# A change to a kernel

A Trainium2 kernel in Tile for eight cores. Each change is traced through the code before it is run; then its result is given, and at the end why.

## The inputs

From the reference program:

~~~python
kernel_name = 'mk_vit_tower_d1_tok_img768_r4_48a25b'
~~~

The reference program's inputs, by name, type and shape, before any split over the cores:

~~~text
x: bfloat16 [64, 3, 96, 96]
L0_tok_conv_w: bfloat16 [192, 3, 16, 16]
L0_tok_conv_b: bfloat16 [192]
L0_tok_pos_table: bfloat16 [1024, 192]
L0_attn_Wq: bfloat16 [192, 192]
L0_attn_Wk: bfloat16 [192, 192]
L0_attn_bk: bfloat16 [192]
L0_attn_Wv: bfloat16 [192, 192]
L0_attn_bv: bfloat16 [192]
L0_attn_gq: bfloat16 [192]
L0_attn_gk: bfloat16 [192]
L0_attn_Wo: bfloat16 [192, 192]
L0_attn_bo: bfloat16 [192]
L0_ffn_Ws: bfloat16 [192, 9]
L0_ffn_bs: bfloat16 [9]
L0_ffn_W1: bfloat16 [9, 192, 768]
L0_ffn_b1: bfloat16 [9, 768]
L0_ffn_W2: bfloat16 [9, 768, 192]
L0_ffn_b2: bfloat16 [9, 192]
~~~

## The kernel

This version passes the check below.

~~~python
import numpy as np
import concourse.bass as bass
import concourse.tile as tile
from concourse import mybir
from concourse.masks import make_identity
BF = mybir.dt.bfloat16
F32 = mybir.dt.float32
I16 = mybir.dt.int16
I32 = mybir.dt.int32
ACT = mybir.ActivationFunctionType
ALU = mybir.AluOpType
AX = mybir.AxisListType
NE = 9
C = 64
NB = 12
NS = NB * C
def input_shard_spec():
    return {"x": (("core_a", "core_b", "hbm"), None, None, None)}
def _pos_rows():
    b = np.arange(1.0 / 32, 1.0, 1.0 / 32, dtype=np.float32)
    f = np.arange(0.0, 1.0 - 1e-06, 1.0 / 6, dtype=np.float32)
    r = np.searchsorted(b, f, side="right")
    return [int(v) for v in r]
def kernel(tc, ins, outs):
    nc = tc.nc
    out = outs[0][:]
    ins = {k: v[:] for k, v in ins.items()}
    V, S, G, T = nc.vector, nc.scalar, nc.gpsimd, nc.tensor
    x = ins["x"]
    pr = _pos_rows()
    with (
        tc.sbuf_pool(name="const", bufs=1) as cp,
        tc.sbuf_pool(name="work", bufs=1) as wp,
        tc.psum_pool(name="ps", bufs=6) as pp,
    ):
        def bank(dt=F32):
            return pp.tile([128, 512 if dt == F32 else 1024], dt, tag="b", name="bank")
        with tc.manual_schedule(engines={mybir.EngineType.PE, mybir.EngineType.Activation, mybir.EngineType.DVE, mybir.EngineType.Pool}):
            ident = cp.tile([128, 128], BF, name="ident")
            make_identity(nc, ident[:])
            ones = cp.tile([96, 128], BF, name="ones")
            V.memset(ones[:], 1.0)
            eps = cp.tile([128, 1], F32, name="eps")
            V.memset(eps[:], 1e-5)
            zer = cp.tile([128, 256], BF, name="zer")
            V.memset(zer[:], 0.0)
            hb = [pp.tile([128, 512], F32, tag="h%d" % i, name="hb", bufs=1) for i in range(2)]
            def warm(n, first=False):
                for i in range(n):
                    T.matmul(hb[1][:, 256:512], zer[:, 0:128], zer[:], start=(first and i == 0), stop=False, skip_group_check=True)
            X = wp.tile([96, 3, 8, 96], BF, name="X")
            for c in range(3):
                (nc.scalar if c == 1 else nc.sync).dma_start(
                    out=X[:, c].rearrange("g p w -> g (p w)"),
                    in_=x[:, c].rearrange("b (g p) w -> g b (p w)", p=8))
            S.preload_act_table_set("natural_log_exp_and_others")
            cw = wp.tile([96, 2, 768], BF, name="cw")
            nc.sync.dma_start(
                out=cw[:], in_=ins["L0_tok_conv_w"].rearrange("(a p) c h w -> p a (c h w)", a=2))
            wnat = wp.tile([96, 4, 2, 194], BF, name="wnat")
            V.memset(wnat[:, 0, :, 192:193], 0.0)
            gq = cp.tile([96, 2], BF, name="gq")
            gk = cp.tile([96, 2], BF, name="gk")
            def load_w(wi, q):
                q.dma_start(out=wnat[:, wi, :, 0:192],
                            in_=ins["L0_attn_W" + "qkvo"[wi]].rearrange("(a p) d -> p a d", a=2))
            def load_b(wi, q):
                q.dma_start(out=wnat[:, wi, :, 192], in_=ins["L0_attn_b" + "qkvo"[wi]].rearrange("(a p) -> p a", a=2))
            posb = cp.tile([37, 192], BF, name="posb")
            pt = ins["L0_tok_pos_table"]
            with nc.allow_non_contiguous_dma(reason="small"):
                load_w(0, nc.sync)
                load_w(1, nc.sync)
                load_b(1, nc.sync)
                load_w(2, nc.sync)
                load_w(3, nc.sync)
                load_b(2, nc.sync)
                load_b(3, nc.sync)
                nc.sync.dma_start(out=gq[:], in_=ins["L0_attn_gq"].rearrange("(a p) -> p a", a=2))
                nc.sync.dma_start(out=gk[:], in_=ins["L0_attn_gk"].rearrange("(a p) -> p a", a=2))
            s1, s2 = pr[1] - pr[0], pr[3] - pr[0]
            assert pr == [pr[0] + s1 * (i % 3) + s2 * (i // 3) for i in range(6)]
            for i in range(6):
                src = bass.AP(tensor=pt.tensor, offset=pt.offset + (pr[i] * 32 + pr[0]) * 192,
                              ap=[[s2 * 192, 2], [s1 * 192, 3], [1, 192]])
                G.dma_start(out=posb[6 * i : 6 * i + 6, :], in_=src)
            G.dma_start(out=posb[36:37, :], in_=ins["L0_tok_conv_b"].unsqueeze(0))
            w1t = [cp.tile([105, NE, 2, 768], BF, name="w1"), cp.tile([105, 4, 2, 768], BF, name="w1o")]
            w2t = [cp.tile([128, NE, 3, 2, 192], BF, name="w2"), cp.tile([128, 4, 3, 2, 192], BF, name="w2o")]
            for e0, e1 in ((0, 1), (1, 3), (3, 6), (6, 9)):
                nc.sync.dma_start(
                    out=w1t[0][0:96, e0:e1].rearrange("p e a f -> p (e a) f"),
                    in_=ins["L0_ffn_W1"][e0:e1].rearrange("e (a p) f -> p (e a) f", a=2))
                nc.sync.dma_start(
                    out=w2t[0][:, e0:e1].rearrange("p e j r d -> p (e j) (r d)"),
                    in_=ins["L0_ffn_W2"][e0:e1].rearrange("e (j p r) d -> p (e j) (r d)", j=3, r=2))
            ws = cp.tile([97, 2, NE], BF, name="ws")
            b2c = cp.tile([1, 192], BF, name="b2c")
            b2s = cp.tile([9, 192], BF, name="b2s")
            V.memset(b2s[:], 0.0)
            with nc.allow_non_contiguous_dma(reason="small"):
                G.dma_start(out=ws[0:96], in_=ins["L0_ffn_Ws"].rearrange("(a p) e -> p a e", a=2))
            G.dma_start(out=ws[96:97, 0, :], in_=ins["L0_ffn_bs"].unsqueeze(0))
            G.dma_start(out=b2c[:], in_=ins["L0_ffn_b2"][0:1])
            G.dma_start(out=b2s[1:9], in_=ins["L0_ffn_b2"][1:9])
            for g, ne in ((0, NE), (1, 4)):
                nc.sync.dma_start(out=w1t[g][96:105, :, 0, :],
                                  in_=ins["L0_ffn_b1"].unsqueeze(1).to_broadcast([NE, ne, 768]))
            oneh = cp.tile([37, 8, 36], BF, name="oneh")
            V.memset(oneh[:], 1.0)
            V.tensor_copy(oneh[0:36], ident[0:36, 0:36].unsqueeze(1).to_broadcast([36, 8, 36]))
            identf = cp.tile([96, 96], F32, name="identf")
            V.tensor_copy(identf[:], ident[0:96, 0:96])
            mc = cp.tile([96, 2], BF, name="mc")
            hi = float(np.frombuffer((np.array([1 / 192], np.float32).view(np.uint32) & 0xFFFF0000).tobytes(), np.float32)[0])
            V.memset(mc[:, 0:1], -hi)
            V.memset(mc[:, 1:2], hi - 1 / 192)
            xT = wp.tile([97, 2, 320], BF, name="xT")
            kT = wp.tile([96, 2, 320], BF, name="kT")
            oT = wp.tile([97, 2, 288], BF, name="oT")
            x2T = wp.tile([97, 2, 288], BF, name="x2T")
            ve = wp.tile([128, 4, 2, 12, 16], BF, name="ve")
            bm = cp.tile([96, 6], F32, name="bm")
            G.memset(bm[:], 1.0)
            G.affine_select(out=bm[:], in_=bm[:], pattern=[[-16, 6]], compare_op=ALU.is_ge,
                            fill=0.0, base=0, channel_multiplier=1)
            G.affine_select(out=bm[:], in_=bm[:], pattern=[[16, 6]], compare_op=ALU.is_ge,
                            fill=0.0, base=15, channel_multiplier=-1)
            pm = cp.tile([96, 2], F32, name="pm")
            G.tensor_tensor(pm[:], bm[:, 0:2], bm[:, 2:4], ALU.add)
            G.tensor_tensor(pm[:], pm[:], bm[:, 4:6], ALU.add)
            V.memset(xT[:, :, 288:320], 0.0)
            V.memset(kT[:, :, 288:320], 0.0)
            G.memset(ve[:], 0.0)
            G.memset(xT[96:97, 1, 0:288], 1.0)
            G.memset(oT[96:97, 1, :], 1.0)
            G.memset(x2T[96:97, 0, :], 1.0)
            gg = cp.tile([96, 2], F32, name="gg")
            G.tensor_tensor(gg[:], gq[:], gk[:], ALU.mult)
            G.tensor_scalar(gg[:], gg[:], 0.25, None, op0=ALU.mult)
            xk = wp.tile([128, 6, 8, 6, 6], BF, name="xk")
            Xr = wp.tile([96, 3, 6, 8, 16], BF, name="Xr")
            cwT = cp.tile([128, 6, 192], BF, name="cwT")
            pxs = []
            def reorder(c):
                V.tensor_copy(Xr[:, c], X[:, c].rearrange("g p (j q) -> g j p q", q=16))
            def tr(c):
                px = bank(BF)
                pxs.append(px)
                for j in range(6):
                    T.transpose(px[:, j * 96 : j * 96 + 96], Xr[:, c, j].rearrange("g p q -> g (p q)"),
                                ident[0:96, 0:96])
            def cpk(c):
                for ph in range(2):
                    dst = xk[:, 2 * c + ph].rearrange("p b i j -> p j i b")
                    srct = pxs[c][:, 0:576].rearrange("p (j i h b) -> p h j i b", j=6, i=6, h=2)[:, ph]
                    if ph == 0:
                        V.tensor_copy(dst, srct)
                    else:
                        S.copy(dst, srct)
            warm(13, True)
            reorder(0)
            tr(0)
            warm(2)
            reorder(1)
            tr(1)
            warm(2)
            cpk(0)
            reorder(2)
            pcs = []
            for k2 in range(2):
                pc = bank(BF)
                pcs.append(pc)
                for kk in range(3):
                    for a in range(2):
                        k = 3 * k2 + kk
                        T.transpose(pc[:, kk * 192 + a * 96 : kk * 192 + a * 96 + 96],
                                    cw[:, a, k * 128 : k * 128 + 128], ident[0:96, 0:96])
            tr(2)
            cpk(1)
            for k2 in range(2):
                (V.tensor_copy if k2 == 0 else S.copy)(
                    cwT[:, 3 * k2 : 3 * k2 + 3, :], pcs[k2][:, 0:576].rearrange("p (k h) -> p k h", k=3))
            cpk(2)
            xkf = xk[:].rearrange("p k b i j -> p k (b i j)")
            oneh_f = oneh[:].rearrange("p b t -> p (b t)")
            H = [hb[0][0:96, 0:192], hb[0][0:96, 192:384], hb[1][0:96, 0:192]]
            for k in range(4):
                for t in range(3):
                    T.matmul(H[t], xkf[:, k, t::3], cwT[:, k, :], start=(k == 0 and t != 1), stop=False,
                             skip_group_check=True)
            wT = cp.tile([97, 2, 4, 192], BF, name="wT")
            pws = []
            for w in range(2):
                p = bank()
                pws.append(p)
                for a in range(2):
                    mm = 97 if (a and w) else 96
                    for o in range(2):
                        T.matmul(p[0:mm, a * 193 + o * 96 : a * 193 + o * 96 + 96],
                                 wnat[:, w, o, a * 96 : a * 96 + mm], ident[0:96, 0:96],
                                 start=(a == 0 and o == 0), stop=True, skip_group_check=True)
                    for o in range(2):
                        for c in range(2):
                            T.matmul(p[0:mm, a * 193 + 192 : a * 193 + 193],
                                     wnat[:, w, o, a * 96 : a * 96 + mm], mc[:, c : c + 1],
                                     start=False, stop=(o + c == 2), skip_group_check=True)
            pvo = bank(BF)
            for wi in range(2, 4):
                for a in range(2):
                    for o in range(2):
                        c0 = (wi - 2) * 384 + a * 192 + o * 96
                        T.transpose(pvo[0:97, c0 : c0 + 96],
                                    wnat[:, wi, o, a * 96 : a * 96 + 97], ident[0:96, 0:96])
            for t in range(3):
                for k in range(4, 6):
                    T.matmul(H[t], xkf[:, k, t::3], cwT[:, k, :], start=False, stop=False, skip_group_check=True)
                T.matmul(H[t], oneh_f[:, t::3], posb[:], start=False, stop=False, skip_group_check=True)
            warm(10)
            wmn = wp.tile([97, 2, 2], F32, name="wmn")
            for w in range(2):
                S.copy(wmn[0:96, w, :], pws[w][0:96, 192:386:193])
                if w:
                    S.copy(wmn[96:97, w, 1:2], pws[w][96:97, 385:386])
                for a in range(2):
                    mm = 97 if (a and w) else 96
                    S.activation(wT[0:mm, a, w, :], pws[w][0:mm, a * 193 : a * 193 + 192], ACT.Identity,
                                 bias=wmn[0:mm, w, a : a + 1])
            def stats(tag):
                mv = wp.tile([96, 3, 2], F32, name="mv" + tag)
                r = wp.tile([96, 3], F32, name="r" + tag)
                st = [wp.tile([96, 6], F32, name="st" + tag, tag="st%s%d" % (tag, t)) for t in range(3)]
                def rstd(t0, t1):
                    S.activation(r[:, t0:t1], mv[:, t0:t1, 1], ACT.Ln, bias=eps[0:96])
                    S.activation(r[:, t0:t1], r[:, t0:t1], ACT.Exp, scale=-0.5)
                V.bn_stats(st[0][:], H[0])
                V.bn_stats(st[1][:], H[1])
                V.bn_aggr(mv[:, 0, :], st[0][:])
                rstd(0, 1)
                V.bn_stats(st[2][:], H[2])
                V.bn_aggr(mv[:, 1, :], st[1][:])
                V.bn_aggr(mv[:, 2, :], st[2][:])
                rstd(1, 3)
                return mv, r
            mv1, r1 = stats("1")
            xl = wp.tile([96, 3, 192], BF, name="xl")
            px = bank(BF)
            nmr = wp.tile([96, 2], F32, name="nmr")
            def normalise(t, dst, mv, r, n):
                src = H[t] if n == 0 else H[t].rearrange("p (a d) -> p a d", a=2)
                if t == 2:
                    V.tensor_scalar(nmr[:, n : n + 1], mv[:, t, 0:1], r[:, t : t + 1], -1.0, op0=ALU.mult, op1=ALU.mult)
                    S.activation(dst, src, ACT.Identity, bias=nmr[:, n : n + 1], scale=r[:, t : t + 1])
                else:
                    V.tensor_scalar(dst, src, mv[:, t, 0:1], r[:, t : t + 1], op0=ALU.subtract, op1=ALU.mult)
            for t in (0, 2, 1):
                normalise(t, xl[:, t, :], mv1, r1, 0)
            for t in (0, 1, 2):
                for a in range(2):
                    T.transpose(px[0:96, t * 192 + 96 * a : t * 192 + 96 * a + 96], xl[:, t, a * 96 : a * 96 + 96],
                                ident[0:96, 0:96])
                (V.tensor_copy if t == 1 else S.copy)(
                    xT[0:96, :, t:288:3], px[0:96, 192 * t : 192 * t + 192].rearrange("p (a c) -> p a c", a=2))
                warm(2)
            warm(2)
            psqk = []
            sq = wp.tile([96, 2, 2, 288], BF, name="sq")
            rs = wp.tile([96, 2, 288], F32, name="rs")
            qn = wp.tile([96, 2, 288], BF, name="qn")
            qeo = wp.tile([96, 2, 2, 288], BF, name="qeo")
            for w in range(2):
                for a in range(2):
                    p = bank()
                    psqk.append(p)
                    T.matmul(p[0:96, 0:288], wT[0:96, 0, w, a * 96 : a * 96 + 96], xT[0:96, 0, 0:288],
                             start=True, stop=False)
                    T.matmul(p[0:96, 0:288], wT[0 : 96 + w, 1, w, a * 96 : a * 96 + 96], xT[0 : 96 + w, 1, 0:288],
                             start=False, stop=True)
                    S.activation(sq[:, w, a, :], p[0:96, 0:288], ACT.Square)
            for wi in range(2, 4):
                V.tensor_copy(wT[:, :, wi, :],
                              pvo[0:97, (wi - 2) * 384 : (wi - 1) * 384].rearrange("p (a d) -> p a d", a=2))
            for w in range(2):
                p = bank()
                for a in range(2):
                    T.matmul(p[0:96, 0:288], ones[0:96, 0:96], sq[:, w, a, :], start=(a == 0), stop=(a == 1))
                S.activation(rs[:, w, :], p[0:96, 0:288], ACT.Ln, bias=eps[0:96], scale=1.0 / 192)
                S.activation(rs[:, w, :], rs[:, w, :], ACT.Exp, scale=-0.5)
            for a in range(2):
                V.tensor_tensor(qn[:, a, :], psqk[a][0:96, 0:288], rs[:, 0, :], ALU.mult)
            for a in range(2):
                S.activation(qeo[:, a, 1, :], qn[:, a, :], ACT.Copy, scale=pm[:, 1:2])
                V.tensor_scalar(qeo[:, a, 0, :], qn[:, a, :], pm[:, 0:1], None, op0=ALU.mult)
                V.scalar_tensor_tensor(out=kT[:, a, 0:288], in0=psqk[2 + a][0:96, 0:288], scalar=gg[:, a : a + 1],
                                       in1=rs[:, 1, :], op0=ALU.mult, op1=ALU.mult)
            warm(2)
            for t in range(3):
                T.matmul(H[t], ident[0:96, 0:96], xl[:, t, :], start=False, stop=False, skip_group_check=True)
            vsb = wp.tile([128, 4, 192], F32, name="vsb")
            for p4 in range(2):
                pv = bank()
                for pp_ in range(2):
                    p2 = 2 * p4 + pp_
                    for i in range(2):
                        for a in range(2):
                            c0 = (2 * p2 + i) * 36
                            kk = 96 + a
                            T.matmul(pv[64 * i : 64 * i + 64, 192 * pp_ : 192 * pp_ + 192], xT[0:kk, a, c0 : c0 + 64],
                                     wT[0:kk, a, 2, :], start=(a == 0), stop=(a == 1))
                S.copy(vsb[:, 2 * p4 : 2 * p4 + 2, :], pv[:, 0:384].rearrange("p (b d) -> p b d", b=2))
            E = wp.tile([128, 2, 3, 8, 36], BF, name="E")
            z = wp.tile([128, 2, 2, 2, 3, 2], F32, name="z")
            sc = {}
            for g in range(2):
                for jj in range(3):
                    s = sc[g, jj] = bank()
                    for u in range(2):
                        for a in range(2):
                            for i in range(2):
                                c0 = (4 * g + 2 * u + i) * 36
                                T.matmul(s[64 * i : 64 * i + 64, (2 * u + a) * 72 : (2 * u + a) * 72 + 72],
                                         kT[32 * jj : 32 * jj + 32, a, c0 : c0 + 64],
                                         qeo[32 * jj : 32 * jj + 32, a, :, c0 : c0 + 36],
                                         start=(u == 0 and a == 0), stop=False, skip_group_check=True)
            for g in range(2):
                for jj in range(3):
                    s = sc[g, jj]
                    nm = wp.tile([128, 8], BF, name="nm", tag="nm%d%d" % (g, jj))
                    V.tensor_reduce(nm[:], s[:, 0:288].rearrange("p (h q) -> p h q", h=8), axis=AX.X,
                                    op=ALU.max, negate=True)
                    T.matmul(s[:, 0:288], ident[:], nm[:].unsqueeze(2).to_broadcast([128, 8, 36]),
                             start=False, stop=True, skip_group_check=True)
                    S.activation(E[:, g, jj].rearrange("p h q -> p (h q)"), s[:, 0:288], ACT.Exp)
                    warm(1)
            po = [bank(), bank()]
            for g in range(2):
                for jj in range(3):
                    V.tensor_reduce(
                        z[:, g, :, :, jj, :], E[:, g, jj].rearrange("p (u a o) q -> p u a o q", u=2, a=2),
                        axis=AX.X, op=ALU.add)
                V.reciprocal(z[:, g].rearrange("p u a j o -> p (u a j o)"),
                             z[:, g].rearrange("p u a j o -> p (u a j o)"))
                warm(10)
                for u in range(2):
                    p2 = 2 * g + u
                    vv = ve[:, p2].rearrange("p o h d -> p (o h d)")
                    dst = bass.AP(tensor=vv.tensor, offset=vv.offset,
                                  ap=[list(vv.ap[0]), [32, 6], [208, 2], [1, 16]])
                    V.tensor_tensor(
                        dst, vsb[:, p2, :].rearrange("p (h two d) -> p h two d", two=2, d=16),
                        z[:, g, u].rearrange("p a j o -> p (a j) o").unsqueeze(3).to_broadcast([128, 6, 2, 16]),
                        ALU.mult)
                    for a in range(2):
                        for o in range(2):
                            for jj in range(3):
                                for i in range(2):
                                    hp_ = 3 * a + jj
                                    T.matmul(po[i][32 * jj : 32 * jj + 32, a * 144 + p2 * 36 : a * 144 + p2 * 36 + 36],
                                             ve[64 * i : 64 * i + 36, p2, o, 2 * hp_ : 2 * hp_ + 2, :],
                                             E[64 * i : 64 * i + 36, g, jj, 4 * u + 2 * a + o, :],
                                             start=(o == 0), stop=(o == 1))
            for i in range(2):
                dst = oT[0:96].rearrange("p a (g two q) -> p a two g q", two=2, q=36)[:, :, i]
                src = po[i][0:96, 0:288].rearrange("p (a g q) -> p a g q", a=2, g=4)
                (V.tensor_copy if i == 0 else S.copy)(dst, src)
            for t in range(3):
                for a in range(2):
                    T.matmul(H[t], oT[0 : 96 + a, a, t::3], wT[0 : 96 + a, a, 3, :], start=False, stop=(a == 1),
                             skip_group_check=True)
            warm(14)
            mv2, r2 = stats("2")
            x2a = wp.tile([96, 3, 2, 105], BF, name="x2a")
            px = bank(BF)
            for t in (0, 2, 1):
                normalise(t, x2a[:, t, :, 0:96], mv2, r2, 1)
            pl = bank()
            for t in (0, 1, 2):
                for a in range(2):
                    T.transpose(px[0:96, t * 192 + 96 * a : t * 192 + 96 * a + 96], x2a[:, t, a, 0:96],
                                ident[0:96, 0:96])
                (S.copy if t == 2 else V.tensor_copy)(
                    x2T[0:96, :, 96 * t : 96 * t + 96],
                    px[0:96, 192 * t : 192 * t + 192].rearrange("p (a c) -> p a c", a=2))
                warm(2)
            dum = wp.tile([96, 1], F32, name="dum")
            S.activation(dum[:], r2[:, 2:3], ACT.Gelu)
            h1 = wp.tile([96, 3, 192], F32, name="h1")
            S.copy(h1[:, 0:2, :], hb[0][0:96, 0:384].rearrange("p (t d) -> p t d", t=2))
            S.copy(h1[:, 2, :], H[2])
            for t in range(3):
                for a in range(2):
                    kk = 97 - a
                    T.matmul(pl[0:96, 16 * t : 16 * t + NE], x2T[0:kk, a, 96 * t : 96 * t + 96], ws[0:kk, a, :],
                             start=(a == 0), stop=(a == 1))
            lg = pl[0:96, 0:48].rearrange("p (t e) -> p t e", t=3)[:, :, 0:NE]
            U = cp.tile([96, 96], BF, name="U")
            G.memset(U[:], 1.0)
            G.affine_select(out=U[:], in_=U[:], pattern=[[1, 96]], compare_op=ALU.is_gt, fill=0.0,
                            base=0, channel_multiplier=-1)
            desc = cp.tile([96, NE], F32, name="desc")
            G.iota(desc[:], pattern=[[-1, NE]], base=16, channel_multiplier=0, allow_small_or_imprecise_dtypes=True)
            Arow = cp.tile([1, 4, 9], BF, name="Arow")
            G.iota(Arow[:], pattern=[[0, 4], [64, NE]], base=-64, channel_multiplier=0, allow_small_or_imprecise_dtypes=True)
            G.memset(Arow[:, :, 0:1], 16384.0)
            G.memset(Arow[:, 3, :], 0.0)
            Crow = cp.tile([96, NE], F32, name="Crow")
            G.iota(Crow[:], pattern=[[64, NE]], base=0, channel_multiplier=0, allow_small_or_imprecise_dtypes=True)
            G.memset(Crow[:, 0:1], 60000.0)
            cD = cp.tile([96, 8], F32, name="cD")
            G.iota(cD[:], pattern=[[-64, 8]], base=512 - 64, channel_multiplier=0, allow_small_or_imprecise_dtypes=True)
            thr = cp.tile([96, 4], F32, name="thr")
            G.iota(thr[:], pattern=[[64, 4]], base=64, channel_multiplier=0, allow_small_or_imprecise_dtypes=True)
            on8 = cp.tile([96, 9], F32, name="on8")
            G.memset(on8[:], 1.0)
            bix = cp.tile([1, 4], F32, name="bix")
            G.iota(bix[:], pattern=[[1, 4]], base=0, channel_multiplier=0, allow_small_or_imprecise_dtypes=True)
            ios = cp.tile([96, NS], I16, name="ios")
            G.iota(ios[:], pattern=[[1, NS]], base=0, channel_multiplier=0)
            ioc = cp.tile([128, 6], F32, name="ioc")
            G.iota(ioc[:], pattern=[[128, 6]], base=0, channel_multiplier=1, allow_small_or_imprecise_dtypes=True)
            D = cp.tile([96, NE], F32, name="D")
            G.memset(D[:], 0.0)
            nb = wp.tile([96, 9], F32, name="nb")
            G.memset(nb[:], 0.0)
            hc = wp.tile([128, 6, 288], BF, name="hc")
            def fsl(f):
                j, r = f // 2, f % 2
                return slice(j * 256 + r, (j + 1) * 256, 2)
            def common1(f):
                p = bank()
                for a in range(2):
                    kk = 97 - a
                    T.matmul(p[:, 0:288], w1t[0][0:kk, 0, a, fsl(f)], x2T[0:kk, a, :], start=(a == 0), stop=(a == 1))
                S.activation(hc[:, f, :], p[:, 0:288], ACT.Gelu)
            pd = bank()
            T.matmul(pd[0:96, 0:36], ones[0:1, 0:96], Arow[:].rearrange("p t e -> p (t e)"), start=True, stop=False,
                     skip_group_check=True)
            common1(0)
            common1(1)
            m = wp.tile([96, 3], F32, name="m")
            V.tensor_reduce(m[:], lg, axis=AX.X, op=ALU.max)
            zl = wp.tile([96, 3, NE], F32, name="zl")
            V.tensor_tensor(zl[:], lg, m[:].unsqueeze(2).to_broadcast([96, 3, NE]), ALU.subtract)
            w9 = wp.tile([96, 3, NE], F32, name="w9")
            V.scalar_tensor_tensor(out=w9[:], in0=zl[:], scalar=0.0,
                                   in1=desc[:].unsqueeze(1).to_broadcast([96, 3, NE]),
                                   op0=ALU.is_equal, op1=ALU.mult)
            wm = wp.tile([96, 3], F32, name="wm")
            V.tensor_reduce(wm[:], w9[:], axis=AX.X, op=ALU.max)
            oh = x2a[:, :, 0, 96:105]
            V.tensor_tensor(oh, w9[:], wm[:].unsqueeze(2).to_broadcast([96, 3, NE]), ALU.is_equal)
            for t in range(3):
                T.matmul(pd[0:96, 9 * (t + 1) : 36], ones[0:96, 0:96],
                         x2a[:, t, 0:1, 96:105].to_broadcast([96, 3 - t, NE]), start=False, stop=False,
                         skip_group_check=True)
            T.matmul(pd[0:96, 0:27], U[:], oh, start=False, stop=True, skip_group_check=True)
            cnt = pd[0:96, 28:36]
            R = pd[0:96, 0:27].rearrange("p (t e) -> p t e", t=3)
            for f in range(2, 6):
                common1(f)
            cmp0 = wp.tile([96, 8, 4], F32, name="cmp0")
            V.tensor_tensor(cmp0[:], cnt.unsqueeze(2).to_broadcast([96, 8, 4]),
                            thr[:].unsqueeze(1).to_broadcast([96, 8, 4]), ALU.is_gt)
            ge = wp.tile([96, 3, NE], F32, name="ge")
            og = wp.tile([96, 3, 2, NE], F32, name="og")
            V.tensor_tensor(ge[:], R, Crow[:].unsqueeze(1).to_broadcast([96, 3, NE]), ALU.is_ge)
            V.tensor_reduce(nb[:, 1:9], cmp0[:], axis=AX.X, op=ALU.add)
            V.tensor_tensor(og[:, :, 0, :], R, oh, ALU.mult)
            inc = wp.tile([96, 9], F32, name="inc")
            V.tensor_tensor_scan(out=inc[:], data0=on8[:], data1=nb[:], initial=0.0, op0=ALU.mult, op1=ALU.add)
            V.tensor_tensor(ge[:], ge[:], oh, ALU.mult)
            V.scalar_tensor_tensor(out=D[:, 1:9], in0=inc[:, 0:8], scalar=64.0, in1=cD[:], op0=ALU.mult, op1=ALU.add)
            cmp = wp.tile([1, 4, 8], F32, name="cmp")
            eo = wp.tile([1, 4], F32, name="eo")
            eoi = wp.tile([1, 4], I32, name="eoi")
            V.tensor_tensor(cmp[:], inc[0:1, 1:9].unsqueeze(1).to_broadcast([1, 4, 8]),
                            bix[:].unsqueeze(2).to_broadcast([1, 4, 8]), ALU.is_le)
            V.tensor_tensor(og[:, :, 1, :], ge[:], D[:].unsqueeze(1).to_broadcast([96, 3, NE]), ALU.mult)
            V.tensor_reduce(eo[:], cmp[:], axis=AX.X, op=ALU.add)
            pos = wp.tile([96, 3], F32, name="pos")
            V.tensor_reduce(pos[:], og[:].rearrange("p t x e -> p t (x e)"), axis=AX.X, op=ALU.add)
            V.tensor_scalar(eoi[:], eo[:], 1.0, 8.0, op0=ALU.add, op1=ALU.min)
            evs = []
            for b in range(4):
                ev = nc.sync.value_load(eoi[0:1, b : b + 1], min_val=0, max_val=8)
                evs.append(ev)
                nc.sync.dma_start(
                    out=w1t[1][0:96, b],
                    in_=ins["L0_ffn_W1"][bass.ds(ev, 1)].rearrange("e (a p) f -> p (e a) f", a=2))
            for b in range(4):
                nc.sync.dma_start(
                    out=w2t[1][:, b].rearrange("p j r d -> p j (r d)"),
                    in_=ins["L0_ffn_W2"][bass.ds(evs[b], 1)].rearrange("e (j p r) d -> p (e j) (r d)", j=3, r=2))
            Pn = wp.tile([96, 3, NS], BF, name="Pn")
            for t in range(3):
                V.tensor_scalar(Pn[:, t, :], ios[:], pos[:, t : t + 1], None, op0=ALU.is_equal)
            th = wp.tile([96, 2, 3, NE], F32, name="th")
            S.activation(th[:, 0], zl[:], ACT.Tanh, scale=0.5)
            V.tensor_scalar(th[:, 1], th[:, 0], -1.0, 1.0, op0=ALU.mult, op1=ALU.add)
            V.reciprocal(th[:, 1], th[:, 1])
            V.scalar_tensor_tensor(out=th[:, 0], in0=th[:, 0], scalar=1.0, in1=th[:, 1], op0=ALU.add, op1=ALU.mult)
            pz = wp.tile([96, 3], F32, name="pz")
            V.tensor_reduce(pz[:], th[:, 0], axis=AX.X, op=ALU.add)
            V.reciprocal(pz[:], pz[:])
            c0 = wp.tile([96, 3], F32, name="c0")
            V.scalar_tensor_tensor(out=c0[:], in0=x2a[:, :, 0, 96], scalar=-1.0, in1=pz[:], op0=ALU.add, op1=ALU.mult)
            V.tensor_scalar(c0[:], c0[:], 1.0, None, op0=ALU.add)
            acc = wp.tile([96, 3, 192], F32, name="acc")
            def common2(t):
                p = bank()
                T.matmul(p[0:96, 0:192], ones[0:1, 0:96], b2c[:], start=True, stop=False)
                for f in range(6):
                    T.matmul(p[0:96, 0:192], hc[:, f, 96 * t : 96 * t + 96], w2t[0][:, 0, f // 2, f % 2, :],
                             start=False, stop=(f == 5))
                V.scalar_tensor_tensor(out=acc[:, t, :], in0=p[0:96, 0:192], scalar=c0[:, t : t + 1],
                                       in1=h1[:, t, :], op0=ALU.mult, op1=ALU.add)
            xs = wp.tile([105, 2, NS], BF, name="xs")
            pg = [bank() for _ in range(4)]
            for t in range(3):
                for hs in range(2):
                    for a in range(2):
                        mm = 105 if a == 0 else 96
                        T.matmul(pg[2 * hs + a][0:mm, 0:384], x2a[:, t, a, 0:mm], Pn[:, t, 384 * hs : 384 * hs + 384],
                                 start=(t == 0), stop=(t == 2))
            for hs in range(2):
                for a in range(2):
                    mm = 105 if a == 0 else 96
                    (V.tensor_copy if a == 0 else S.copy)(xs[0:mm, a, 384 * hs : 384 * hs + 384],
                                                          pg[2 * hs + a][0:mm, 0:384])
            for t in range(3):
                common2(t)
            pq = bank()
            for t in range(3):
                T.matmul(pq[:, 96 * t : 96 * t + 96], pos[:, t : t + 1].to_broadcast([96, 128]), identf[:],
                         start=True, stop=True)
            posr = wp.tile([128, 288], I16, name="posr")
            V.tensor_copy(posr[:], pq[:, 0:288])
            PT = wp.tile([128, 6, 288], BF, name="PT")
            for c in range(6):
                V.tensor_scalar(PT[:, c, :], posr[:], ioc[:, c : c + 1], None, op0=ALU.is_equal)
            ohT = wp.tile([9, 288], BF, name="ohT")
            po_ = bank(BF)
            for t in range(3):
                T.transpose(po_[0:9, 96 * t : 96 * t + 96], x2a[:, t, 0, 96:105], ident[0:96, 0:96])
            V.tensor_copy(ohT[:], po_[0:9, 0:288])
            hr = wp.tile([128, NB, 6, C], BF, name="hr")
            def wsel(blk):
                return (0, blk + 1) if blk < 8 else (1, blk - 8)
            for blk in range(NB):
                g, e = wsel(blk)
                p = bank()
                for f in range(6):
                    for a in range(2):
                        kk = 105 if a == 0 else 96
                        T.matmul(p[:, C * f : C * f + C], w1t[g][0:kk, e, a, fsl(f)],
                                 xs[0:kk, a, C * blk : C * blk + C], start=(a == 0), stop=(a == 1))
                S.activation(hr[:, blk].rearrange("p f s -> p (f s)"), p[:, 0 : 6 * C], ACT.Gelu)
            y = wp.tile([128, 6, 192], BF, name="y")
            for c in range(6):
                p = bank()
                for f in range(6):
                    for i in range(2):
                        g, e = wsel(2 * c + i)
                        T.matmul(p[64 * i : 64 * i + 64, 0:192], hr[:, 2 * c + i, f, :],
                                 w2t[g][:, e, f // 2, f % 2, :], start=(f == 0), stop=(f == 5))
                V.tensor_copy(y[:, c, :], p[:, 0:192])
            fin = wp.tile([96, 3, 192], BF, name="fin")
            pf = [bank() for _ in range(3)]
            for t in range(3):
                T.matmul(pf[t][0:96, 0:192], ohT[:, 96 * t : 96 * t + 96], b2s[:], start=True, stop=False)
            for c in range(6):
                for t in range(3):
                    T.matmul(pf[t][0:96, 0:192], PT[:, c, 96 * t : 96 * t + 96], y[:, c, :], start=False, stop=(c == 5))
            for t in range(3):
                V.scalar_tensor_tensor(
                    out=fin[:, t, :], in0=pf[t][0:96, 0:192], scalar=pz[:, t : t + 1],
                    in1=acc[:, t, :], op0=ALU.mult, op1=ALU.add)
        every = wp.tile([96, 8, 576], BF, name="every")
        with tc.collective(replica_groups=[list(range(8))], shared_outs=[every[:]], sems=1) as cc:
            (recv,) = cc.sems
            incv = cc.remote_dma_broadcast_einops(
                every[:], fin[:].rearrange("p t d -> p (t d)"), remote_sem=recv, repeat="R p f -> S p R f")
            cc.wait_inc(recv, incv, acquire=[every[:]])
        of = out.rearrange("(r g) s d -> r (g s) d", r=8).rearrange("r (p t) d -> p r (t d)", t=3)
        nc.sync.dma_start(out=of, in_=every[:])
~~~

## The check

Each version is built for the chip and then run in the instruction-level simulator with its race detector on. The run must end, and the outputs must be finite and agree with the reference within bounds. A version can fail by a data race, a semaphore race, a deadlock, NaN or inf, wrong values, a read of memory that it has not written, or a refusal by the build. The simulator fills memory that was never written with NaN and refuses most reads of bytes that still belong to an earlier tile. Tile gives a tile its slot at its first write; tiles of one tag take their slots in the order in which the code first writes them, while other ready work may be reordered; a deadlock over slots is found when the kernel is built.

## Change 1, to the kernel above

~~~diff
--- before.py
+++ after.py
@@ -31,7 +31,7 @@
     with (
         tc.sbuf_pool(name="const", bufs=1) as cp,
         tc.sbuf_pool(name="work", bufs=1) as wp,
-        tc.psum_pool(name="ps", bufs=6) as pp,
+        tc.psum_pool(name="ps", bufs=5) as pp,
     ):
         def bank(dt=F32):
             return pp.tile([128, 512 if dt == F32 else 1024], dt, tag="b", name="bank")
@@ -45,9 +45,10 @@
             zer = cp.tile([128, 256], BF, name="zer")
             V.memset(zer[:], 0.0)
             hb = [pp.tile([128, 512], F32, tag="h%d" % i, name="hb", bufs=1) for i in range(2)]
+            wb = pp.tile([128, 512], F32, tag="w", name="wb", bufs=1)
             def warm(n, first=False):
                 for i in range(n):
-                    T.matmul(hb[1][:, 256:512], zer[:, 0:128], zer[:], start=(first and i == 0), stop=False, skip_group_check=True)
+                    T.matmul(wb[:, 0:256], zer[:, 0:128], zer[:], start=(first and i == 0), stop=False, skip_group_check=True)
             X = wp.tile([96, 3, 8, 96], BF, name="X")
             for c in range(3):
                 (nc.scalar if c == 1 else nc.sync).dma_start(
@@ -66,7 +67,8 @@
                             in_=ins["L0_attn_W" + "qkvo"[wi]].rearrange("(a p) d -> p a d", a=2))
             def load_b(wi, q):
                 q.dma_start(out=wnat[:, wi, :, 192], in_=ins["L0_attn_b" + "qkvo"[wi]].rearrange("(a p) -> p a", a=2))
-            posb = cp.tile([37, 192], BF, name="posb")
+            posb = cp.tile([96, 192], BF, name="posb")
+            V.memset(posb[:], 0.0)
             pt = ins["L0_tok_pos_table"]
             with nc.allow_non_contiguous_dma(reason="small"):
                 load_w(0, nc.sync)
@@ -95,18 +97,19 @@
                     out=w2t[0][:, e0:e1].rearrange("p e j r d -> p (e j) (r d)"),
                     in_=ins["L0_ffn_W2"][e0:e1].rearrange("e (j p r) d -> p (e j) (r d)", j=3, r=2))
             ws = cp.tile([97, 2, NE], BF, name="ws")
-            b2c = cp.tile([1, 192], BF, name="b2c")
-            b2s = cp.tile([9, 192], BF, name="b2s")
-            V.memset(b2s[:], 0.0)
+            b2c = cp.tile([96, 192], BF, name="b2c")
+            G.memset(b2c[:], 0.0)
+            b2s = cp.tile([96, 192], BF, name="b2s")
+            G.memset(b2s[:], 0.0)
             with nc.allow_non_contiguous_dma(reason="small"):
                 G.dma_start(out=ws[0:96], in_=ins["L0_ffn_Ws"].rearrange("(a p) e -> p a e", a=2))
             G.dma_start(out=ws[96:97, 0, :], in_=ins["L0_ffn_bs"].unsqueeze(0))
-            G.dma_start(out=b2c[:], in_=ins["L0_ffn_b2"][0:1])
+            G.dma_start(out=b2c[0:1], in_=ins["L0_ffn_b2"][0:1])
             G.dma_start(out=b2s[1:9], in_=ins["L0_ffn_b2"][1:9])
             for g, ne in ((0, NE), (1, 4)):
                 nc.sync.dma_start(out=w1t[g][96:105, :, 0, :],
                                   in_=ins["L0_ffn_b1"].unsqueeze(1).to_broadcast([NE, ne, 768]))
-            oneh = cp.tile([37, 8, 36], BF, name="oneh")
+            oneh = cp.tile([96, 8, 36], BF, name="oneh")
             V.memset(oneh[:], 1.0)
             V.tensor_copy(oneh[0:36], ident[0:36, 0:36].unsqueeze(1).to_broadcast([36, 8, 36]))
             identf = cp.tile([96, 96], F32, name="identf")
@@ -245,56 +248,57 @@
             mv1, r1 = stats("1")
             xl = wp.tile([96, 3, 192], BF, name="xl")
             px = bank(BF)
-            nmr = wp.tile([96, 2], F32, name="nmr")
             def normalise(t, dst, mv, r, n):
                 src = H[t] if n == 0 else H[t].rearrange("p (a d) -> p a d", a=2)
-                if t == 2:
-                    V.tensor_scalar(nmr[:, n : n + 1], mv[:, t, 0:1], r[:, t : t + 1], -1.0, op0=ALU.mult, op1=ALU.mult)
-                    S.activation(dst, src, ACT.Identity, bias=nmr[:, n : n + 1], scale=r[:, t : t + 1])
-                else:
-                    V.tensor_scalar(dst, src, mv[:, t, 0:1], r[:, t : t + 1], op0=ALU.subtract, op1=ALU.mult)
-            for t in (0, 2, 1):
+                V.tensor_scalar(dst, src, mv[:, t, 0:1], r[:, t : t + 1], op0=ALU.subtract, op1=ALU.mult)
+            for t in range(3):
                 normalise(t, xl[:, t, :], mv1, r1, 0)
             for t in (0, 1, 2):
                 for a in range(2):
                     T.transpose(px[0:96, t * 192 + 96 * a : t * 192 + 96 * a + 96], xl[:, t, a * 96 : a * 96 + 96],
                                 ident[0:96, 0:96])
-                (V.tensor_copy if t == 1 else S.copy)(
+                S.copy(
                     xT[0:96, :, t:288:3], px[0:96, 192 * t : 192 * t + 192].rearrange("p (a c) -> p a c", a=2))
                 warm(2)
             warm(2)
-            psqk = []
+            psqk = {}
             sq = wp.tile([96, 2, 2, 288], BF, name="sq")
             rs = wp.tile([96, 2, 288], F32, name="rs")
             qn = wp.tile([96, 2, 288], BF, name="qn")
+            kr = wp.tile([96, 2, 288], BF, name="kr")
             qeo = wp.tile([96, 2, 2, 288], BF, name="qeo")
-            for w in range(2):
+            for w in (1, 0):
                 for a in range(2):
                     p = bank()
-                    psqk.append(p)
+                    psqk[w, a] = p
                     T.matmul(p[0:96, 0:288], wT[0:96, 0, w, a * 96 : a * 96 + 96], xT[0:96, 0, 0:288],
                              start=True, stop=False)
                     T.matmul(p[0:96, 0:288], wT[0 : 96 + w, 1, w, a * 96 : a * 96 + 96], xT[0 : 96 + w, 1, 0:288],
                              start=False, stop=True)
-                    S.activation(sq[:, w, a, :], p[0:96, 0:288], ACT.Square)
-            for wi in range(2, 4):
-                V.tensor_copy(wT[:, :, wi, :],
-                              pvo[0:97, (wi - 2) * 384 : (wi - 1) * 384].rearrange("p (a d) -> p a d", a=2))
-            for w in range(2):
+                    if w == 0:
+                        S.activation(sq[:, w, a, :], p[0:96, 0:288], ACT.Square)
+                    else:
+                        V.tensor_copy(kr[:, a, :], p[0:96, 0:288])
+                        V.tensor_tensor(sq[:, w, a, :], kr[:, a, :], kr[:, a, :], ALU.mult)
+            def ssq(w):
                 p = bank()
                 for a in range(2):
                     T.matmul(p[0:96, 0:288], ones[0:96, 0:96], sq[:, w, a, :], start=(a == 0), stop=(a == 1))
                 S.activation(rs[:, w, :], p[0:96, 0:288], ACT.Ln, bias=eps[0:96], scale=1.0 / 192)
                 S.activation(rs[:, w, :], rs[:, w, :], ACT.Exp, scale=-0.5)
+            for t in range(2):
+                T.matmul(H[t], ident[0:96, 0:96], xl[:, t, :], start=False, stop=False, skip_group_check=True)
+            warm(2)
+            ssq(0)
+            ssq(1)
             for a in range(2):
-                V.tensor_tensor(qn[:, a, :], psqk[a][0:96, 0:288], rs[:, 0, :], ALU.mult)
+                V.tensor_tensor(qn[:, a, :], psqk[0, a][0:96, 0:288], rs[:, 0, :], ALU.mult)
+                V.tensor_scalar(qeo[:, a, 0, :], qn[:, a, :], pm[:, 0:1], None, op0=ALU.mult)
+                S.activation(qeo[:, a, 1, :], qn[:, a, :], ACT.Copy, scale=pm[:, 1:2])
             for a in range(2):
-                S.activation(qeo[:, a, 1, :], qn[:, a, :], ACT.Copy, scale=pm[:, 1:2])
-                V.tensor_scalar(qeo[:, a, 0, :], qn[:, a, :], pm[:, 0:1], None, op0=ALU.mult)
-                V.scalar_tensor_tensor(out=kT[:, a, 0:288], in0=psqk[2 + a][0:96, 0:288], scalar=gg[:, a : a + 1],
+                V.scalar_tensor_tensor(out=kT[:, a, 0:288], in0=kr[:, a, :], scalar=gg[:, a : a + 1],
                                        in1=rs[:, 1, :], op0=ALU.mult, op1=ALU.mult)
-            warm(2)
-            for t in range(3):
+            for t in range(2, 3):
                 T.matmul(H[t], ident[0:96, 0:96], xl[:, t, :], start=False, stop=False, skip_group_check=True)
             vsb = wp.tile([128, 4, 192], F32, name="vsb")
             for p4 in range(2):
@@ -308,47 +312,57 @@
                             T.matmul(pv[64 * i : 64 * i + 64, 192 * pp_ : 192 * pp_ + 192], xT[0:kk, a, c0 : c0 + 64],
                                      wT[0:kk, a, 2, :], start=(a == 0), stop=(a == 1))
                 S.copy(vsb[:, 2 * p4 : 2 * p4 + 2, :], pv[:, 0:384].rearrange("p (b d) -> p b d", b=2))
-            E = wp.tile([128, 2, 3, 8, 36], BF, name="E")
-            z = wp.tile([128, 2, 2, 2, 3, 2], F32, name="z")
+            E = wp.tile([128, 2, 4, 3, 2, 36], BF, name="E")
+            z = wp.tile([128, 2, 2, 12], F32, name="z")
             sc = {}
+            def score(g, jj, a):
+                s = sc[g, jj]
+                for u in range(2):
+                    for i in range(2):
+                        c0 = (4 * g + 2 * u + i) * 36
+                        T.matmul(s[64 * i : 64 * i + 64, (2 * u + a) * 72 : (2 * u + a) * 72 + 72],
+                                 kT[32 * jj : 32 * jj + 32, a, c0 : c0 + 64],
+                                 qeo[32 * jj : 32 * jj + 32, a, :, c0 : c0 + 36],
+                                 start=(u == 0 and a == 0), stop=False, skip_group_check=True)
+            def expo(g, jj):
+                s = sc[g, jj]
+                nm = wp.tile([128, 8], BF, name="nm", tag="nm%d%d" % (g, jj))
+                V.tensor_reduce(nm[:], s[:, 0:288].rearrange("p (h q) -> p h q", h=8), axis=AX.X,
+                                op=ALU.max, negate=True)
+                T.matmul(s[:, 0:288], ident[:], nm[:].unsqueeze(2).to_broadcast([128, 8, 36]),
+                         start=False, stop=True, skip_group_check=True)
+                S.activation(E[:, g, :, jj].rearrange("p b o q -> p b (o q)"),
+                             s[:, 0:288].rearrange("p (b c) -> p b c", b=4), ACT.Exp)
+                warm(1)
             for g in range(2):
                 for jj in range(3):
-                    s = sc[g, jj] = bank()
-                    for u in range(2):
-                        for a in range(2):
-                            for i in range(2):
-                                c0 = (4 * g + 2 * u + i) * 36
-                                T.matmul(s[64 * i : 64 * i + 64, (2 * u + a) * 72 : (2 * u + a) * 72 + 72],
-                                         kT[32 * jj : 32 * jj + 32, a, c0 : c0 + 64],
-                                         qeo[32 * jj : 32 * jj + 32, a, :, c0 : c0 + 36],
-                                         start=(u == 0 and a == 0), stop=False, skip_group_check=True)
+                    if (g, jj) != (1, 2):
+                        sc[g, jj] = bank()
+                        score(g, jj, 0)
             for g in range(2):
                 for jj in range(3):
-                    s = sc[g, jj]
-                    nm = wp.tile([128, 8], BF, name="nm", tag="nm%d%d" % (g, jj))
-                    V.tensor_reduce(nm[:], s[:, 0:288].rearrange("p (h q) -> p h q", h=8), axis=AX.X,
-                                    op=ALU.max, negate=True)
-                    T.matmul(s[:, 0:288], ident[:], nm[:].unsqueeze(2).to_broadcast([128, 8, 36]),
-                             start=False, stop=True, skip_group_check=True)
-                    S.activation(E[:, g, jj].rearrange("p h q -> p (h q)"), s[:, 0:288], ACT.Exp)
-                    warm(1)
+                    if (g, jj) != (1, 2):
+                        score(g, jj, 1)
+            for g, jj in ((0, 0), (0, 1), (0, 2), (1, 0), (1, 1)):
+                expo(g, jj)
+            sc[1, 2] = bank()
+            score(1, 2, 0)
+            score(1, 2, 1)
+            expo(1, 2)
             po = [bank(), bank()]
             for g in range(2):
-                for jj in range(3):
-                    V.tensor_reduce(
-                        z[:, g, :, :, jj, :], E[:, g, jj].rearrange("p (u a o) q -> p u a o q", u=2, a=2),
-                        axis=AX.X, op=ALU.add)
-                V.reciprocal(z[:, g].rearrange("p u a j o -> p (u a j o)"),
-                             z[:, g].rearrange("p u a j o -> p (u a j o)"))
+                V.tensor_reduce(z[:, g].rearrange("p u h -> p (u h)"),
+                                E[:, g].rearrange("p b j o q -> p (b j o) q"), axis=AX.X, op=ALU.add)
+                V.reciprocal(z[:, g].rearrange("p u h -> p (u h)"), z[:, g].rearrange("p u h -> p (u h)"))
                 warm(10)
                 for u in range(2):
                     p2 = 2 * g + u
                     vv = ve[:, p2].rearrange("p o h d -> p (o h d)")
                     dst = bass.AP(tensor=vv.tensor, offset=vv.offset,
                                   ap=[list(vv.ap[0]), [32, 6], [208, 2], [1, 16]])
-                    V.tensor_tensor(
+                    (V if g else G).tensor_tensor(
                         dst, vsb[:, p2, :].rearrange("p (h two d) -> p h two d", two=2, d=16),
-                        z[:, g, u].rearrange("p a j o -> p (a j) o").unsqueeze(3).to_broadcast([128, 6, 2, 16]),
+                        z[:, g, u].rearrange("p (h o) -> p h o", o=2).unsqueeze(3).to_broadcast([128, 6, 2, 16]),
                         ALU.mult)
                     for a in range(2):
                         for o in range(2):
@@ -357,7 +371,7 @@
                                     hp_ = 3 * a + jj
                                     T.matmul(po[i][32 * jj : 32 * jj + 32, a * 144 + p2 * 36 : a * 144 + p2 * 36 + 36],
                                              ve[64 * i : 64 * i + 36, p2, o, 2 * hp_ : 2 * hp_ + 2, :],
-                                             E[64 * i : 64 * i + 36, g, jj, 4 * u + 2 * a + o, :],
+                                             E[64 * i : 64 * i + 36, g, 2 * u + a, jj, o, :],
                                              start=(o == 0), stop=(o == 1))
             for i in range(2):
                 dst = oT[0:96].rearrange("p a (g two q) -> p a two g q", two=2, q=36)[:, :, i]
@@ -371,14 +385,14 @@
             mv2, r2 = stats("2")
             x2a = wp.tile([96, 3, 2, 105], BF, name="x2a")
             px = bank(BF)
-            for t in (0, 2, 1):
+            for t in range(3):
                 normalise(t, x2a[:, t, :, 0:96], mv2, r2, 1)
             pl = bank()
             for t in (0, 1, 2):
                 for a in range(2):
                     T.transpose(px[0:96, t * 192 + 96 * a : t * 192 + 96 * a + 96], x2a[:, t, a, 0:96],
                                 ident[0:96, 0:96])
-                (S.copy if t == 2 else V.tensor_copy)(
+                S.copy(
                     x2T[0:96, :, 96 * t : 96 * t + 96],
                     px[0:96, 192 * t : 192 * t + 192].rearrange("p (a c) -> p a c", a=2))
                 warm(2)
@@ -399,10 +413,12 @@
                             base=0, channel_multiplier=-1)
             desc = cp.tile([96, NE], F32, name="desc")
             G.iota(desc[:], pattern=[[-1, NE]], base=16, channel_multiplier=0, allow_small_or_imprecise_dtypes=True)
-            Arow = cp.tile([1, 4, 9], BF, name="Arow")
-            G.iota(Arow[:], pattern=[[0, 4], [64, NE]], base=-64, channel_multiplier=0, allow_small_or_imprecise_dtypes=True)
-            G.memset(Arow[:, :, 0:1], 16384.0)
-            G.memset(Arow[:, 3, :], 0.0)
+            Arow = cp.tile([96, 4, 9], BF, name="Arow")
+            G.memset(Arow[:], 0.0)
+            G.iota(Arow[0:1], pattern=[[0, 4], [64, NE]], base=-64, channel_multiplier=0,
+                   allow_small_or_imprecise_dtypes=True)
+            G.memset(Arow[0:1, :, 0:1], 16384.0)
+            G.memset(Arow[0:1, 3, :], 0.0)
             Crow = cp.tile([96, NE], F32, name="Crow")
             G.iota(Crow[:], pattern=[[64, NE]], base=0, channel_multiplier=0, allow_small_or_imprecise_dtypes=True)
             G.memset(Crow[:, 0:1], 60000.0)
@@ -420,6 +436,8 @@
             G.iota(ioc[:], pattern=[[128, 6]], base=0, channel_multiplier=1, allow_small_or_imprecise_dtypes=True)
             D = cp.tile([96, NE], F32, name="D")
             G.memset(D[:], 0.0)
+            ohT = wp.tile([96, 288], BF, name="ohT")
+            G.memset(ohT[:], 0.0)
             nb = wp.tile([96, 9], F32, name="nb")
             G.memset(nb[:], 0.0)
             hc = wp.tile([128, 6, 288], BF, name="hc")
@@ -433,7 +451,7 @@
                     T.matmul(p[:, 0:288], w1t[0][0:kk, 0, a, fsl(f)], x2T[0:kk, a, :], start=(a == 0), stop=(a == 1))
                 S.activation(hc[:, f, :], p[:, 0:288], ACT.Gelu)
             pd = bank()
-            T.matmul(pd[0:96, 0:36], ones[0:1, 0:96], Arow[:].rearrange("p t e -> p (t e)"), start=True, stop=False,
+            T.matmul(pd[0:96, 0:36], ones[0:96, 0:96], Arow[:].rearrange("p t e -> p (t e)"), start=True, stop=False,
                      skip_group_check=True)
             common1(0)
             common1(1)
@@ -508,7 +526,7 @@
             acc = wp.tile([96, 3, 192], F32, name="acc")
             def common2(t):
                 p = bank()
-                T.matmul(p[0:96, 0:192], ones[0:1, 0:96], b2c[:], start=True, stop=False)
+                T.matmul(p[0:96, 0:192], ones[0:96, 0:96], b2c[:], start=True, stop=False)
                 for f in range(6):
                     T.matmul(p[0:96, 0:192], hc[:, f, 96 * t : 96 * t + 96], w2t[0][:, 0, f // 2, f % 2, :],
                              start=False, stop=(f == 5))
@@ -538,11 +556,10 @@
             PT = wp.tile([128, 6, 288], BF, name="PT")
             for c in range(6):
                 V.tensor_scalar(PT[:, c, :], posr[:], ioc[:, c : c + 1], None, op0=ALU.is_equal)
-            ohT = wp.tile([9, 288], BF, name="ohT")
             po_ = bank(BF)
             for t in range(3):
                 T.transpose(po_[0:9, 96 * t : 96 * t + 96], x2a[:, t, 0, 96:105], ident[0:96, 0:96])
-            V.tensor_copy(ohT[:], po_[0:9, 0:288])
+            V.tensor_copy(ohT[0:9, :], po_[0:9, 0:288])
             hr = wp.tile([128, NB, 6, C], BF, name="hr")
             def wsel(blk):
                 return (0, blk + 1) if blk < 8 else (1, blk - 8)
~~~

### Trace

1. Hunks in order.
- Pool "ps": `bufs=6` becomes 5.
- New PSUM tile `wb`, tag "w"; `warm` now writes `wb[:, 0:256]` in place of `hb[1]`.
- `posb` grows to 96 rows with a memset.
- `b2c`, `b2s` and `oneh` grow to 96 rows, with memsets of the first two on G.
- `nmr` goes and `normalise` is all on V; the xT copies are all on S; `psqk` becomes a dict, with w=1 first; `kr` is new; `ssq` is a function; the residual matmuls are split; a block around `pvo` is removed.
- `E` and `z` change layout; scores are split by `a`; five score banks are opened, then the sixth; `ve` is written on G for g=0.
- The second norm moves to V and its copies to S.
- `Arow` has 96 rows; `ohT` is allocated and zeroed earlier with 96 rows; the matmuls with `ones` contract over 96 rows.

2. PSUM space. There are 5 banks of tag "b", two of h0/h1 and one of "w": 8 banks of 2 KiB. The Trainium skill gives 8 banks per partition. It fits exactly.

3. Warm-up and the has_written bits. `warm(13, True)` formerly cleared the bits of hb[1]; now it clears those of `wb`. Does H[2], which lives in hb[1], still start clean? The loop has `start=(k == 0 and t != 1)`, so t=2 at k=0 starts and clears its own bank. H[1] does not start, but H[0] in the same bank is issued just before and clears it, so H[1] overwrites. `wb` is read by nothing. This closes.

4. Enlarged contractions. `oneh` rows 37..95 are 1.0 from `V.memset(oneh[:], 1.0)`, and `posb` rows 37..95 are 0 from its memset; row 36 stays one times the conv bias. The DMAs into `posb` rows 0..36 follow the memset in the code, and Tile orders the two writes. `b2c` has rows 1..95 zero and `b2c[0:1]` loaded. `Arow[0:1]` gets iota and memsets after the full memset. `ohT` is used whole against `b2s` whole; rows 9..95 are zero in both. `ones` has 96 rows. All finite, with unchanged sums.

5. Slots of tag "b", 5 of them. Through the front: px0, px1, pc0, pc1, px2 take five; then pws0 and pws1 need px0 and px1 released, which cpk(0) and cpk(1) do, ahead in V and S order. pvo and the next px take the slots that pc0, pc1 and px2 leave after the cwT copies and cpk(2). No PE instruction needed by those copies comes after the allocation.

6. The psqk stage. The order is psqk[1,0], [1,1], [0,0], [0,1], ssq(0), ssq(1). The w=1 banks end with `V.tensor_copy(kr[:, a, :], p[0:96, 0:288])`, which needs only those matmuls. The w=0 banks last until `qn`, which needs `ssq(0)`. At ssq(1): two w=0 banks plus two ssq banks is 4. No cycle. The kT update reads `kr`, written for a=0 and 1 before it.

7. The removed block. The old lines were
`for wi in range(2, 4): V.tensor_copy(wT[:, :, wi, :], pvo[0:97, ...])`.
Is that copy placed anywhere else in the new version? The `+` lines of every hunk hold no `pvo` and no store into `wT`. The hunk headers also agree: the hunk at old 245 lands at new 248, the three lines of growth coming from the `wb`, `posb` and `b2c` hunks, so nothing is inserted unseen between.

8. Who then writes `wT[:, :, 2, :]` and `wT[:, :, 3, :]`? The tile is `cp.tile([97, 2, 4, 192], BF)`, with no memset. The only remaining writer is
`S.activation(wT[0:mm, a, w, :], ...)` with `for w in range(2)`. That fills index 0 and 1 only. The `pvo` transposes into PSUM still run, but nothing reads them.

9. First reader. In the vsb loop, p4=0, pp_=0, i=0, a=0:
`T.matmul(pv[0:64, 0:192], xT[0:96, 0, 0:64], wT[0:96, 0, 2, :], start=True, ...)`. The moving operand is 192 columns of bf16 in 96 partitions that no instruction ever writes. Tile can derive no dependency from a write that does not exist, and `const` is a bufs=1 pool with one tile per name, so those bytes are fresh. In the simulator they are NaN. This happens on every schedule and every core. The same applies later to `wT[0 : 96 + a, a, 3, :]` in the output projection.

10. What follows from it: pv is NaN, `S.copy(vsb...)` carries it, `ve` takes it, then po, oT and H, so the output could not be right even if the read itself were let through.

11. Scores with five banks. sc[0,0]..sc[1,1] are opened by `score(g, jj, 0)`; the two pv banks are released by the S copies, earlier on S than any Exp. `score(..., 0)` starts at u=0 for i=0 and i=1, whose outputs are quadrants 0-1 and 2-3, so neither clears the other; a=1 finds clear bits and overwrites. sc[1,2] needs sc[0,0] released, after expo(0,0), all of whose parts precede it in program order. po then takes two further slots as the Exps finish. No deadlock.

12. Layouts. E is indexed [g, 2u+a, jj, o, q]; z flattens (b j o), so z[g,u] is 6a+2j+o, and "(h o)" gives h=3a+j. The head order agrees with `hp_`. The G `tensor_tensor` for g=0 reads vsb and z and writes ve, all in SBUF, so the rule that GpSimd cannot touch PSUM is kept.

13. The rest. pg opens 4 banks after pl and pd are consumed by V instructions that precede Pn; pf opens 3. These fit in five. The second norm and the x2T copies change engine only, with both tiles written before use.

14. Weighing. The build shows no slot cycle and no space excess. The certain fault is the vanished copy: the V and output-projection weights in `wT` are read but never written. The forecast is a read of unwritten memory at the first `pv` matmul, with NaN as its consequence; a report by NaN is the nearest alternative.

Verdict before the run: it reads memory that it has not written, or goes out of bounds (chance of passing: 3 in 100).

### Result

The version read memory that it had not written, or went out of bounds.

~~~text
concourse.bass_interp.WorkerFailure: Worker process crashed during simulation: 1 (exit code 1), 2 (exit code 1), 3 (exit code 1), 4 (exit code 1), 5 (exit code 1), 6 (exit code 1), 7 (exit code 1), 8 (exit code 1)
Worker 1 raised RuntimeError: Attempt to read data for sbuf tensor wT_278 (id: 37) accessed memory that's uninitialized
(The other workers' errors are in this exception's `raised`, and on stderr.)
~~~

## Trying a fix

Steps 7 to 9 already found this fault: the uninitialized sbuf tensor `wT_278` (id: 37) that Worker 1 reports is `wT`, whose entries 2 and 3 lost their copies from `pvo`. A repair must write both after the transposes and before the matmuls that read them.

~~~diff
--- before.py
+++ after.py
@@ -281,4 +281,7 @@
                         V.tensor_copy(kr[:, a, :], p[0:96, 0:288])
                         V.tensor_tensor(sq[:, w, a, :], kr[:, a, :], kr[:, a, :], ALU.mult)
+            for wi in range(2, 4):
+                V.tensor_copy(wT[:, :, wi, :],
+                              pvo[0:97, (wi - 2) * 384 : (wi - 1) * 384].rearrange("p (a d) -> p a d", a=2))
             def ssq(w):
                 p = bank()
~~~

The two copies write `wT` entries 2 and 3 on all 97 rows before their readers. They keep `pvo` live through the four `psqk` banks, which makes five; `ssq(0)` then takes a slot freed by a `kr` copy that precedes them on V, so no slot cycle should arise. The remaining risk is values: `kr` rounds K to bf16 before its square and product, and the new score and `E` layouts have not yet been tested to the end. Chance of passing: 90 in 100.

The patched version passed the check.

The passing run confirms that the two restored `wT` entries cure the fault, and that no slot cycle or bound failure lay behind it in the check; the patched version was not run on a chip. The patch restores the two copies at about their old place and gives up no part of the change. The copies could also stand before `for w in (1, 0):`, which would let `pvo` go before the `psqk` banks.

## Why change 1 failed

The rule that decides the case, that a plain matmul's read of never-written SBUF bytes, as here, is refused, comes from the check and the message. Before the change, the dropped loop filled both indices ahead of the `pv` and output-projection matmuls. A chip would be harmed too (not run): by the code, the matmuls would take leftover bytes as the value and output weights.

The trace in hindsight. Steps 7 to 9 decided it. Two side remarks are false. Step 11: "earlier on S than any Exp"; the Exps in `ssq` and those that `stats("1")` issues through `rstd` come before the `vsb` copies, and those of `expo` and of `stats("2")` come after. Step 13: "change engine only"; the loop order goes from (0, 2, 1) to 0, 1, 2, and for t=2 a scale-and-bias activation with `nmr` becomes one subtract-multiply. Neither touches the finding. The patched version keeps the five banks, the `ones` contractions and the G write of `ve`, and passes, which settles those doubts for the check.

To carry over. When a rewritten block drops a copy into a tile that is filled one index at a time, list each index that later instructions read and find its remaining writer in the new code.
